# A change to a kernel

A Trainium2 kernel in Tile. Each change is traced through the code before it is run; then its result is given, and at the end why.

## The inputs

From the reference program:

~~~python
kernel_name = 'mk_xattn_ffn_d2_seqx_r8_3b5448'
~~~

The reference program's inputs, by name, type and shape:

~~~text
x: float32 [4, 256, 512]
ctx_4096: float32 [4, 1601, 512]
L0_xattn_Wq_d: float32 [512, 64]
L0_xattn_W_qk: float32 [64, 512]
L0_xattn_Wkv_d: float32 [512, 32]
L0_xattn_Wv_u: float32 [32, 512]
L0_ffn_weight_q: int32 [512, 512]
L0_ffn_scale: float32 [512, 4]
L0_ffn_zero_point: float32 [512, 4]
L0_ffn_bias: float32 [512]
L1_xattn_Wq: float32 [1536, 512]
L1_xattn_Wk: float32 [384, 512]
L1_xattn_Wv: float32 [384, 512]
L1_xattn_Wo: float32 [512, 1536]
L1_ffn_W: float32 [512, 512]
L1_ffn_b: float32 [512]
L1_ffn_A: float32 [512, 32]
L1_ffn_Bmat: float32 [32, 512]
L1_ffn_LiMEs: float32 [8, 32]
~~~

## The kernel

This version passes the check below. Lines that stand in the diff are not repeated here, as marked.

~~~python
import math
from contextlib import ExitStack
import concourse.bass as bass
import concourse.tile as tile
from concourse import bass_isa, mybir
from concourse._compat import with_exitstack
from concourse.masks import make_identity
F32 = mybir.dt.float32
I32 = mybir.dt.int32
AF = mybir.ActivationFunctionType
ALU = mybir.AluOpType
AX = mybir.AxisListType
P = 128
B, T, D = 4, 256, 512
S = 1601
NQ = T // P
NC = D // P
NT = B * NQ
LN_EPS = 1e-5
H0, L0 = 16, 32
LQ = 64
H1, KV, HD = 16, 4, 96
G = H1 // KV
S1 = T + S
R, E = 32, 8
LORA_SCALE = 16.0 / R
GATE_EPS = 1e-6
def splits(n, size):
    return [(a, min(size, n - a)) for a in range(0, n, size)]
@with_exitstack
def xattn_ffn_x2_kernel(
    ctx: ExitStack,
    tc: tile.TileContext,
    x: bass.AP,
    ctxT: bass.AP,
    wq_d: bass.AP,
    w_qk: bass.AP,
    wkv_d: bass.AP,
    wv_u: bass.AP,
    w0qT: bass.AP,
    scaleT: bass.AP,
    zeroT: bass.AP,
    b0: bass.AP,
    wqT: bass.AP,
    wkT: bass.AP,
    wvT: bass.AP,
    woT: bass.AP,
    w1T: bass.AP,
    b1: bass.AP,
    a_lo: bass.AP,
    b_lo: bass.AP,
    limes: bass.AP,
    limesT: bass.AP,
    out: bass.AP,
):
    nc = tc.nc
    const = ctx.enter_context(tc.tile_pool(name="const", bufs=1))
    big = ctx.enter_context(tc.tile_pool(name="big", bufs=1))
    work = ctx.enter_context(tc.tile_pool(name="work", bufs=2))
    small = ctx.enter_context(tc.tile_pool(name="small", bufs=4))
    psum = ctx.enter_context(
# ... lines 62 to 86 stand in the diff
        for c in range(NC):
            nc.sync.dma_start(out=t[:, c, :], in_=ctxT[b, c * P : (c + 1) * P, :])
        return t
    load_x(0)
    wq_d_sb = const.tile([P, NC, LQ], F32, name="wq_d_sb")
    nc.sync.dma_start(out=wq_d_sb, in_=wq_d.rearrange("(c p) n -> p c n", p=P))
    w_qk_sb = const.tile([LQ, H0, 4, L0], F32, name="w_qk_sb")
    for r in range(4):
        nc.sync.dma_start(
            out=w_qk_sb[:, :, r, :], in_=w_qk.rearrange("q (h l) -> q h l", l=L0)
        )
# ... lines 98 to 124 stand in the diff
        t = const.tile([P, k, n], F32, name=name)
# ... lines 126 to 135 stand in the diff
    nc.sync.dma_start(out=b_rows[0:R, :], in_=b_lo)
    nc.sync.dma_start(out=b_rows[R : R + 1, :], in_=b1)
    limesT_sb = const.tile([R, E], F32, name="limesT_sb")
    nc.sync.dma_start(out=limesT_sb, in_=limesT)
    limes_bd = const.tile([B * E, B, R], F32, name="limes_bd")
    nc.gpsimd.memset(limes_bd, 0.0)
    for b in range(B):
        nc.sync.dma_start(out=limes_bd[b * E : (b + 1) * E, b, :], in_=limes)
    zT = const.tile([R + 1, B * T], F32, name="zT")
# ... lines 145 to 151 stand in the diff
            nc.vector.bn_stats(st, xs[b * NQ + q])
            nc.vector.bn_aggr(mv[:, q, :], st)
        rstd = small.tile([P, NQ], F32, tag="rstd", name=f"rstd_{name}")
        nc.vector.tensor_scalar(rstd, mv[:, :, 1], LN_EPS, None, ALU.add)
        nc.gpsimd.tensor_tensor(rstd, rstd, neg_half, ALU.pow)
        for q in range(NQ):
            xn = ptile(f"xn_{name}_{q}")
            nc.vector.tensor_scalar(
                xn,
                xs[b * NQ + q],
                mv[:, q, 0:1],
                rstd[:, q : q + 1],
                ALU.subtract,
                ALU.mult,
            )
            tp = aux_psum(f"xn_tp_{name}_{q}")
            for c in range(NC):
                nc.tensor.transpose(
                    tp[:, c * P : (c + 1) * P], xn[:, c * P : (c + 1) * P], ident
                )
            nc.any.tensor_copy(
                xnT[:, :, q * P : (q + 1) * P],
# ... lines 174 to 240 stand in the diff
            nc.tensor.matmul(
                ps[:LQ, :T],
                lhsT=wq_d_sb[:, c, :],
                rhs=xnT[:, c, :],
                start=(c == 0),
                stop=(c == NC - 1),
# ... lines 247 to 277 stand in the diff
                ps = aux_psum(f"q0_ps_{b}_{hg}_{i}")
                for j in range(2):
                    h = hg * 4 + i * 2 + j
                    nc.tensor.matmul(
                        ps[:, j * T : (j + 1) * T],
                        lhsT=w_qk_sb[:, h, :, :].rearrange("q r l -> q (r l)"),
                        rhs=cqT,
# ... lines 285 to 323 stand in the diff
                    ps,
# ... lines 325 to 425 stand in the diff
    def l1_ffn(b):
        xnT = layernorm_T(b, f"f1_{b}")
        ps = aux_psum(f"z_ps_{b}")
        for c in range(NC):
            nc.tensor.matmul(
                ps[:R, :T],
                lhsT=a_sb[:, c, :],
                rhs=xnT[:, c, :],
                start=(c == 0),
                stop=(c == NC - 1),
            )
        nc.any.tensor_copy(zT[:R, b * T : (b + 1) * T], ps[:R, :T])
        ps = aux_psum(f"g_ps_{b}")
        for c in range(NC):
            nc.tensor.matmul(
                ps[:, :E],
                lhsT=xnT[:, c, 1:T:2],
                rhs=w1T_sb[:, c, :E],
                start=(c == 0),
                stop=False,
            )
        nc.tensor.matmul(
            ps[:, :E],
            lhsT=ones[R : R + 1, :],
            rhs=b_rows[R : R + 1, :E],
            start=False,
            stop=True,
        )
        nc.vector.tensor_copy(gate[:, 0, b, :], ps[:, :E])
        ps = aux_psum(f"d_ps_{b}")
        nc.tensor.matmul(
            ps[:, :E],
            lhsT=zT[:R, b * T + 1 : (b + 1) * T : 2],
            rhs=limesT_sb,
            start=True,
            stop=True,
        )
        nc.vector.tensor_copy(gate[:, 1, b, :], ps[:, :E])
        for q in range(NQ):
            ps = aux_psum(f"f1_ps_{b}_{q}")
            for c in range(NC):
                nc.tensor.matmul(
                    ps,
                    lhsT=xnT[:, c, q * P : (q + 1) * P],
                    rhs=w1T_sb[:, c, :],
                    start=(c == 0),
                    stop=(c == NC - 1),
                )
            xt = xs[b * NQ + q]
            nc.vector.tensor_tensor(xt, xt, ps, ALU.add)
    for b in range(B):
# ... lines 477 to 486 stand in the diff
    nc.gpsimd.partition_all_reduce(top, peak, P, bass_isa.ReduceOp.max)
    inv = small.tile([P, 2], F32, tag="inv", bufs=1, name="inv")
    nc.vector.tensor_scalar(inv, top, GATE_EPS, None, ALU.max)
    nc.vector.reciprocal(inv, inv)
    nc.vector.tensor_scalar(inv, inv, 0.5, None, ALU.mult)
    def gtile(name):
        return small.tile([P, B, E], F32, tag=name, bufs=1, name=name)
    def gcol(name):
        return small.tile([P, B], F32, tag=name, bufs=1, name=name)
    def wide(col):
        return col[:, :, None].to_broadcast([P, B, E])
    logits = gtile("logits")
    nc.vector.tensor_scalar(logits, gate[:, 0], inv[:, 0:1], None, ALU.mult)
    nc.vector.scalar_tensor_tensor(
        logits, gate[:, 1], inv[:, 1:2], logits, ALU.mult, ALU.add
    )
    lmax = gcol("lmax")
    nc.vector.tensor_reduce(lmax, logits, AX.X, ALU.max)
    nc.vector.tensor_tensor(logits, logits, wide(lmax), ALU.subtract)
    probs = gtile("probs")
    nc.scalar.activation(probs, logits, AF.Exp)
    psums = gcol("psums")
    nc.vector.tensor_reduce(psums, probs, AX.X, ALU.add)
    nc.vector.reciprocal(psums, psums)
    nc.vector.tensor_tensor(probs, probs, wide(psums), ALU.mult)
    ranked = gtile("ranked")
    for b in range(B):
        nc.vector.max(ranked[:, b, :], probs[:, b, :])
    sig = gtile("sig")
    nc.vector.tensor_tensor(
        sig, probs, ranked[:, :, 1:2].to_broadcast([P, B, E]), ALU.subtract
    )
    nc.scalar.activation(sig, sig, AF.Exp, scale=-2.0)
    nc.vector.tensor_scalar(sig, sig, 1.0, None, ALU.add)
    nc.vector.reciprocal(sig, sig)
    nc.vector.tensor_tensor(probs, probs, sig, ALU.mult)
    wsums = gcol("wsums")
    nc.vector.tensor_reduce(wsums, probs, AX.X, ALU.add)
    nc.vector.tensor_scalar(wsums, wsums, 1e-9, None, ALU.add)
    nc.vector.reciprocal(wsums, wsums)
    wts = ptile("wts")
    nc.gpsimd.memset(wts[:, :P], 0.0)
    nc.vector.tensor_tensor(
        wts[:, : B * E].rearrange("p (b e) -> p b e", b=B),
        probs,
        wide(wsums),
        ALU.mult,
# ... lines 534 to 540 stand in the diff
        nc.tensor.matmul(
            mix[:R, b * P : (b + 1) * P],
            lhsT=limes_bd[:, b, :],
            rhs=wtsT[: B * E, :P],
            start=True,
            stop=True,
        )
    pairs = zT[:R, :].rearrange("r (a s) -> r a s", s=2)
    nc.vector.scalar_tensor_tensor(
        pairs,
        pairs,
        LORA_SCALE,
        mix[:R, :, None].to_broadcast([R, B * P, 2]),
        ALU.mult,
        ALU.mult,
    )
    for t in range(NT):
        ps = aux_psum(f"out_ps_{t}")
        nc.tensor.matmul(
            ps,
            lhsT=zT[:, t * P : (t + 1) * P],
            rhs=b_rows[: R + 1, :],
# ... lines 563 to 570 stand in the diff
    import concourse.bacc as bacc
    from concourse.bass_utils import run_bass_kernel_spmd
    a = {k: np.asarray(v) for k, v in inputs.items()}
    ins = [
        ("x", a["x"].reshape(B * T, D)),
        ("ctxT", a["ctx_4096"].transpose(0, 2, 1)),
        ("wq_d", a["L0_xattn_Wq_d"]),
        ("w_qk", a["L0_xattn_W_qk"]),
        ("wkv_d", a["L0_xattn_Wkv_d"]),
        ("wv_u", a["L0_xattn_Wv_u"]),
        ("w0qT", a["L0_ffn_weight_q"].T),
        ("scaleT", a["L0_ffn_scale"].T),
        ("zeroT", a["L0_ffn_zero_point"].T),
        ("b0", a["L0_ffn_bias"].reshape(1, D)),
        ("wqT", a["L1_xattn_Wq"].T),
        ("wkT", a["L1_xattn_Wk"].T),
        ("wvT", a["L1_xattn_Wv"].T),
        ("woT", a["L1_xattn_Wo"].T),
        ("w1T", a["L1_ffn_W"].T),
        ("b1", a["L1_ffn_b"].reshape(1, D)),
        ("a_lo", a["L1_ffn_A"]),
        ("b_lo", a["L1_ffn_Bmat"]),
        ("limes", a["L1_ffn_LiMEs"]),
        ("limesT", a["L1_ffn_LiMEs"].T),
    ]
    nc = bacc.Bacc("TRN2", target_bir_lowering=False, num_devices=1)
    arrays, args = {}, []
    for name, v in ins:
        v = np.ascontiguousarray(v)
        arrays[f"in_{name}"] = v
        dt = mybir.dt.from_np(v.dtype)
        args.append(nc.dram_tensor(f"in_{name}", v.shape, dt, kind="ExternalInput").ap())
    args.append(nc.dram_tensor("out_0", (B * T, D), F32, kind="ExternalOutput").ap())
    with tile.TileContext(nc) as tc:
        xattn_ffn_x2_kernel(tc, *args)
    r = run_bass_kernel_spmd(nc, [arrays], core_ids=[0])
    return r.results[0]["out_0"].reshape(B, T, D)
~~~

## The check

Each version is built for the chip and then run in the instruction-level simulator with its race detector on. The run must end, and the outputs must be finite and agree with the reference within bounds. A version can fail by a data race, a semaphore race, a deadlock, NaN or inf, wrong values, a read of memory that it has not written, or a refusal by the build. The simulator fills memory that was never written with NaN and refuses most reads of bytes that still belong to an earlier tile. Tile gives a tile its slot at its first write; tiles of one tag take their slots in the order in which the code first writes them, while other ready work may be reordered; a deadlock over slots is found when the kernel is built.

## Change 1, to the kernel above

~~~diff
--- before.py
+++ after.py
@@ -62,25 +62,25 @@
         tc.tile_pool(name="psum", bufs=1, space=bass.MemoryType.PSUM)
     )
     def ptile(name):
-        return work.tile([P, 512], F32, tag="p", bufs=6, name=name)
-    def ttile(name):
-        return work.tile([P, 512], F32, tag="pt", bufs=5, name=name)
+        return work.tile([P, 512], F32, tag="p", bufs=2, name=name)
     def s_psum(name):
-        return psum.tile([P, 512], F32, tag="s", bufs=5, name=name)
+        return psum.tile([P, 4, T], F32, tag="s", bufs=2, name=name)
+    def o_psum(name):
+        return psum.tile([P, T], F32, tag="o", bufs=2, name=name)
     def aux_psum(name):
         return psum.tile([P, 512], F32, tag="aux", bufs=2, name=name)
-    def av_psum(name):
-        return psum.tile([P, 512], F32, tag="av", bufs=1, name=name)
     ident = const.tile([P, P], F32, name="ident")
     make_identity(nc, ident)
     ones = const.tile([P, P], F32, name="ones")
     nc.gpsimd.memset(ones, 1.0)
     neg_half = const.tile([P, NQ], F32, name="neg_half")
     nc.gpsimd.memset(neg_half, -0.5)
-    xs = [const.tile([P, D], F32, name=f"x_{t}") for t in range(NT)]
+    xs = {}
+    held = tc.dram_tile([NT * P, D], F32, name="held")
     def load_x(b):
         for q in range(NQ):
             t = b * NQ + q
+            xs[t] = work.tile([P, D], F32, tag="x", bufs=2 * NQ, name=f"x_{t}")
             nc.sync.dma_start(out=xs[t], in_=x[t * P : (t + 1) * P, :])
     def load_ctx(b):
         t = big.tile([P, NC, S], F32, tag="ctxT", name=f"ctxT_{b}")
@@ -98,27 +98,28 @@
     wkv_d_sb = const.tile([P, NC, L0], F32, name="wkv_d_sb")
     nc.sync.dma_start(out=wkv_d_sb, in_=wkv_d.rearrange("(c p) n -> p c n", p=P))
     first_ctx = load_ctx(0)
-    wv_bd = const.tile([P, 4, P], F32, name="wv_bd")
-    nc.gpsimd.memset(wv_bd, 0.0)
-    for j in range(4):
+    wv_h = const.tile([P, H0, 33], F32, name="wv_h")
+    nc.gpsimd.memset(wv_h, 0.0)
+    for r in (0, 64):
         nc.sync.dma_start(
-            out=wv_bd[j * L0 : (j + 1) * L0, :, j * 32 : (j + 1) * 32],
-            in_=wv_u.rearrange("l (g j d) -> l g j d", j=4, d=32)[:, :, j, :],
-        )
-    b_rows = const.tile([65, D], F32, name="b_rows")
-    nc.sync.dma_start(out=b_rows[64:65, :], in_=b0)
+            out=wv_h[r : r + L0, :, 0:32], in_=wv_u.rearrange("l (h d) -> l h d", d=32)
+        )
+        nc.gpsimd.memset(wv_h[r + 32 : r + 33, :, 32:33], 1.0)
+    b_rows = const.tile([R + 1, D], F32, name="b_rows")
+    b0_sb = const.tile([P, D], F32, name="b0_sb")
+    nc.sync.dma_start(out=b0_sb, in_=b0.to_broadcast([P, D]))
     w0T = const.tile([P, NC, D], F32, name="w0T")
     for c in range(NC):
-        raw = work.tile([P, 512], I32, tag="p", bufs=6, name=f"w0_raw_{c}")
+        raw = work.tile([P, 512], I32, tag="S", bufs=7, name=f"w0_raw_{c}")
         nc.sync.dma_start(out=raw, in_=w0qT[c * P : (c + 1) * P, :])
-        zb = ttile(f"w0_zero_{c}")
+        zb = ptile(f"w0_zero_{c}")
         nc.sync.dma_start(out=zb, in_=zeroT[c : c + 1, :].to_broadcast([P, D]))
-        sb = ttile(f"w0_scale_{c}")
+        sb = ptile(f"w0_scale_{c}")
         nc.sync.dma_start(out=sb, in_=scaleT[c : c + 1, :].to_broadcast([P, D]))
-        wf = ptile(f"w0_float_{c}")
+        wf = w0T[:, c, :]
         nc.vector.tensor_copy(wf, raw)
         nc.gpsimd.tensor_tensor(wf, wf, zb, ALU.subtract)
-        nc.gpsimd.tensor_tensor(w0T[:, c, :], wf, sb, ALU.mult)
+        nc.gpsimd.tensor_tensor(wf, wf, sb, ALU.mult)
     def load_weight(src, name):
         n = src.shape[1]
         k = src.shape[0] // P
@@ -126,10 +127,8 @@
         for c in range(k):
             nc.sync.dma_start(out=t[:, c, :], in_=src[c * P : (c + 1) * P, :])
         return t
+    wvT_sb = load_weight(wvT, "wvT_sb")
     wkT_sb = load_weight(wkT, "wkT_sb")
-    wqT_sb = load_weight(wqT, "wqT_sb")
-    wvT_sb = load_weight(wvT, "wvT_sb")
-    woT_sb = load_weight(woT, "woT_sb")
     w1T_sb = load_weight(w1T, "w1T_sb")
     a_sb = const.tile([P, NC, R], F32, name="a_sb")
     nc.sync.dma_start(out=a_sb, in_=a_lo.rearrange("(c p) r -> p c r", p=P))
@@ -145,7 +144,7 @@
     nc.gpsimd.memset(zT[R : R + 1, :], 1.0)
     gate = const.tile([P, 2, B, E], F32, name="gate")
     def layernorm_T(b, name):
-        xnT = work.tile([P, NC, T], F32, tag="xnT", bufs=1, name=f"xnT_{name}")
+        xnT = work.tile([P, NC, T], F32, tag="xnT", bufs=2, name=f"xnT_{name}")
         mv = small.tile([P, NQ, 2], F32, tag="mv", name=f"mv_{name}")
         for q in range(NQ):
             st = small.tile([P, 6], F32, tag="st", name=f"st_{name}_{q}")
@@ -174,67 +173,80 @@
                 tp.rearrange("p (c t) -> p c t", c=NC),
             )
         return xnT
-    def attend(name, nkeys, scores, values, width, av, slot, sums, head):
-        chunks = splits(nkeys, 512)
-        mx = small.tile([P, len(chunks)], F32, tag="mx", name=f"mx_{name}")
-        pss = []
-        for c, (k0, n) in enumerate(chunks):
-            ps = s_psum(f"s_{name}_{c}")
-            scores(ps, c, k0, n)
-            nc.vector.tensor_reduce(mx[:, c : c + 1], ps[:, :n], AX.X, ALU.max)
-            pss.append(ps)
-        nm = small.tile([P, 1], F32, tag="nm", name=f"nm_{name}")
-        nc.vector.tensor_reduce(nm, mx, AX.X, ALU.max, negate=True)
-        last = (nkeys - 1) // P
-        for c, (k0, n) in enumerate(chunks):
-            pe = ptile(f"p_{name}_{c}")
-            nc.scalar.activation(
-                pe[:, :n], pss[c][:, :n], AF.Exp, bias=nm, accum_out=sums[:, head, c : c + 1]
-            )
-            tp = aux_psum(f"tp_{name}_{c}")
-            pt = ttile(f"pt_{name}_{c}")
-            tiles = splits(n, P)
-            for i, (a, w) in enumerate(tiles):
-                nc.tensor.transpose(
-                    tp[:w, i * P : (i + 1) * P], pe[:, a : a + w], ident
-                )
-            full = n // P
-            if full:
-                nc.any.tensor_copy(pt[:, : full * P], tp[:, : full * P])
-            if n % P:
-                w = n % P
-                cols = slice(full * P, (full + 1) * P)
-                nc.any.tensor_copy(pt[:w, cols], tp[:w, cols])
-            for i, (a, w) in enumerate(tiles):
-                k = k0 // P + i
-                nc.tensor.matmul(
-                    av[:, slot * width : (slot + 1) * width],
-                    lhsT=pt[:w, i * P : (i + 1) * P],
-                    rhs=values(k, w),
-                    start=(k == 0),
-                    stop=(k == last),
-                )
-    def normalised(name, av, sums, nheads, width):
-        den = small.tile([P, nheads], F32, tag="den", name=f"den_{name}")
-        nc.vector.tensor_reduce(den, sums, AX.X, ALU.add)
-        nc.vector.reciprocal(den, den)
-        o = ptile(f"o_{name}")
-        n = nheads * width
-        nc.vector.tensor_tensor(
-            o[:, :n].rearrange("p (h d) -> p h d", h=nheads),
-            av[:, :n].rearrange("p (h d) -> p h d", h=nheads),
-            den[:, :, None].to_broadcast([P, nheads, width]),
-            ALU.mult,
-        )
-        tp = aux_psum(f"o_tp_{name}")
-        for i in range(n // P):
+    def softmax_T(name, groups, scores, scale):
+        tiles = []
+        mx = work.tile([P, 2, T], F32, tag="mx", bufs=2, name=f"mx_{name}")
+        for g, n in enumerate(groups):
+            ps = scores(g)
+            st = work.tile([P, 4, T], F32, tag="S", bufs=7, name=f"S_{name}_{g}")
+            nc.scalar.copy(st[:, :n, :], ps[:, :n, :])
+            if g == 0:
+                nc.vector.tensor_tensor(mx, st[:, 0:2, :], st[:, 2:4, :], ALU.max)
+            else:
+                for a, w in splits(n, 2):
+                    nc.vector.tensor_tensor(
+                        mx[:, :w, :], mx[:, :w, :], st[:, a : a + w, :], ALU.max
+                    )
+            tiles.append(st)
+        nc.vector.tensor_tensor(mx[:, 0, :], mx[:, 0, :], mx[:, 1, :], ALU.max)
+        tp = aux_psum(f"mxT_{name}")
+        for q in range(NQ):
             nc.tensor.transpose(
-                tp[:, i * P : (i + 1) * P], o[:, i * P : (i + 1) * P], ident
-            )
-        oT = ttile(f"oT_{name}")
-        nc.any.tensor_copy(oT[:, :n], tp[:, :n])
-        return oT
-    def l0_attention(b, cT):
+                tp[:, q * P : (q + 1) * P], mx[:, 0, q * P : (q + 1) * P], ident
+            )
+        m = small.tile([P, NQ], F32, tag="m", name=f"m_{name}")
+        nc.vector.tensor_reduce(
+            m, tp[:, :T].rearrange("p (q k) -> p q k", q=NQ), AX.X, ALU.max
+        )
+        tp = aux_psum(f"mB_ps_{name}")
+        for q in range(NQ):
+            nc.tensor.transpose(
+                tp[:, q * P : (q + 1) * P], m[:, q : q + 1].to_broadcast([P, P]), ident
+            )
+        mb = work.tile([P, T], F32, tag="mB", bufs=2, name=f"mB_{name}")
+        nc.vector.tensor_copy(mb, tp[:, :T])
+        for st, n in zip(tiles, groups):
+            nc.vector.tensor_tensor(
+                st[:, :n, :],
+                st[:, :n, :],
+                mb[:, None, :].to_broadcast([P, n, T]),
+                ALU.subtract,
+            )
+            nc.scalar.activation(st[:, :n, :], st[:, :n, :], AF.Exp, scale=scale)
+        return tiles
+    FULL = S // P
+    DUP = (FULL + 1) * P - S
+    ctx_at = [t * P for t in range(FULL)] + [S - P]
+    NK0 = FULL + 1
+    def l0_latents(b, cT):
+        ps = aux_psum(f"ckv_ps_{b}")
+        ckvT = work.tile([P, 4, P], F32, tag="ckvT", bufs=1, name=f"ckvT_{b}")
+        for r in range(4):
+            for s in range(4):
+                t = 4 * s + r
+                if t >= NK0:
+                    continue
+                for c in range(NC):
+                    nc.tensor.matmul(
+                        ps[r * L0 : (r + 1) * L0, s * P : (s + 1) * P],
+                        lhsT=wkv_d_sb[:, c, :],
+                        rhs=cT[:, c, ctx_at[t] : ctx_at[t] + P],
+                        start=(c == 0),
+                        stop=(c == NC - 1),
+                    )
+        flat = ckvT.rearrange("p s k -> p (s k)")
+        nc.gpsimd.memset(ckvT[:, 3, :], 0.0)
+        nc.any.tensor_copy(flat[:, : 3 * P], ps[:, : 3 * P])
+        nc.any.tensor_copy(flat[0:L0, 3 * P :], ps[0:L0, 3 * P :])
+        ps = aux_psum(f"ckv_tp_{b}")
+        for s in range(4):
+            nc.tensor.transpose(ps[:, s * P : (s + 1) * P], ckvT[:, s, :], ident)
+        ckv = work.tile([P, 16, 2, L0], F32, tag="ckv", bufs=1, name=f"ckv_{b}")
+        nc.gpsimd.memset(ckv[:, :, 1, :], 1.0)
+        nc.any.tensor_copy(ckv[:, :, 0, :], ps.rearrange("p (t l) -> p t l", l=L0))
+        nc.gpsimd.memset(ckv[0:DUP, FULL, :, :], 0.0)
+        return ckvT, ckv
+    def l0_attention(b, ckvT, ckv):
         xnT = layernorm_T(b, f"a0_{b}")
         ps = aux_psum(f"cq_ps_{b}")
         for c in range(NC):
@@ -247,31 +259,13 @@
             )
         cqT = work.tile([LQ, T], F32, tag="cqT", bufs=1, name=f"cqT_{b}")
         nc.any.tensor_copy(cqT, ps[:LQ, :T])
-        keys = splits(S, 512)
-        ps = aux_psum(f"ckv_ps_{b}")
-        for r, (k0, n) in enumerate(keys):
-            for c in range(NC):
-                nc.tensor.matmul(
-                    ps[r * L0 : (r + 1) * L0, :n],
-                    lhsT=wkv_d_sb[:, c, :],
-                    rhs=cT[:, c, k0 : k0 + n],
-                    start=(c == 0),
-                    stop=(c == NC - 1),
-                )
-        ckvT = work.tile([P, 512], F32, tag="ckvT", bufs=1, name=f"ckvT_{b}")
-        rest = keys[-1][1]
-        nc.gpsimd.memset(ckvT[96:P, :], 0.0)
-        nc.any.tensor_copy(ckvT[0:96, :], ps[0:96, :])
-        nc.any.tensor_copy(ckvT[96:P, :rest], ps[96:P, :rest])
-        ps = aux_psum(f"ckv_tp_{b}")
-        for j in range(4):
-            nc.tensor.transpose(
-                ps[:, j * P : (j + 1) * P], ckvT[:, j * P : (j + 1) * P], ident
-            )
-        ckv = work.tile([P, 4, 4, L0], F32, tag="ckv", bufs=1, name=f"ckv_{b}")
-        nc.any.tensor_copy(ckv.rearrange("p j r l -> p (j r l)"), ps)
-        def values(k, w):
-            return ckv[:w, k % 4, k // 4, :]
+        def tile_of(g, j):
+            return 4 * (2 * (g // 2) + j % 2) + 2 * (g % 2) + j // 2
+        groups = [4, 4, 4, 2]
+        order = [[tile_of(g, j) for j in range(4)] for g in range(3)]
+        order[2] = [8, 12, 9]
+        order.append([10, 11])
+        groups = [4, 4, 3, 2]
         for hg in range(4):
             qr = work.tile([P, 4, T], F32, tag="q", bufs=2, name=f"q0_{b}_{hg}")
             for i in range(2):
@@ -285,39 +279,74 @@
                         start=True,
                         stop=True,
                     )
-                nc.vector.tensor_scalar(
-                    qr[:, 2 * i : 2 * i + 2, :].rearrange("p j t -> p (j t)"),
-                    ps,
-                    1.0 / math.sqrt(L0),
-                    None,
-                    ALU.mult,
+                nc.any.tensor_copy(
+                    qr[:, 2 * i : 2 * i + 2, :].rearrange("p j t -> p (j t)"), ps
                 )
+            oTs = []
+            for j in range(4):
+                h = hg * 4 + j
+                pss = {}
+                def scores(g):
+                    if g % 2 == 0:
+                        for e in (g, g + 1):
+                            pss[e] = s_psum(f"s0_{b}_{h}_{e}")
+                        for s in (2 * (g // 2), 2 * (g // 2) + 1):
+                            for r in range(4):
+                                t = 4 * s + r
+                                if t >= NK0:
+                                    continue
+                                e = g + r // 2
+                                rows = slice(r * L0, (r + 1) * L0)
+                                nc.tensor.matmul(
+                                    pss[e][:, order[e].index(t), :],
+                                    lhsT=ckvT[rows, s, :],
+                                    rhs=qr[rows, j, :],
+                                    start=True,
+                                    stop=True,
+                                )
+                    return pss[g]
+                tiles = softmax_T(f"0_{b}_{h}", groups, scores, 1.0 / math.sqrt(L0))
+                po = o_psum(f"o0_{b}_{h}")
+                for par in range(2):
+                    run = [(e, i) for e in range(4) for i in range(groups[e])]
+                    run = [(e, i) for e, i in run if order[e][i] % 2 == par]
+                    for k, (e, i) in enumerate(run):
+                        nc.tensor.matmul(
+                            po[64 * par : 64 * par + 64, :],
+                            lhsT=ckv[:, order[e][i], :, :].rearrange("p o l -> p (o l)"),
+                            rhs=tiles[e][:, i, :],
+                            start=(k == 0),
+                            stop=(k == len(run) - 1),
+                        )
+                oT = work.tile([P, T], F32, tag="oT0", bufs=4, name=f"oT0_{b}_{h}")
+                nc.any.tensor_copy(oT, po)
+                oTs.append(oT)
             for q in range(NQ):
-                av = av_psum(f"av0_{b}_{hg}_{q}")
-                sums = small.tile([P, 4, 4], F32, tag="sums", name=f"sum0_{b}_{hg}_{q}")
+                ps = aux_psum(f"vu_ps_{b}_{hg}_{q}")
                 for j in range(4):
-                    def scores(ps, c, k0, n):
-                        rows = slice(c * L0, (c + 1) * L0)
-                        nc.tensor.matmul(
-                            ps[:, :n],
-                            lhsT=qr[rows, j, q * P : (q + 1) * P],
-                            rhs=ckvT[rows, :n],
-                            start=True,
-                            stop=True,
-                        )
-                    attend(
-                        f"0_{b}_{hg}_{q}_{j}", S, scores, values, L0, av, j, sums, j
+                    nc.tensor.matmul(
+                        ps[:, j * 33 : (j + 1) * 33],
+                        lhsT=oTs[j][:, q * P : (q + 1) * P],
+                        rhs=wv_h[:, hg * 4 + j, :],
+                        start=True,
+                        stop=True,
                     )
-                oT = normalised(f"0_{b}_{hg}_{q}", av, sums, 4, L0)
-                ps = aux_psum(f"vu_ps_{b}_{hg}_{q}")
-                nc.tensor.matmul(
-                    ps[:, :P], lhsT=oT[:, :P], rhs=wv_bd[:, hg, :], start=True, stop=True
+                ov = ps[:, : 4 * 33].rearrange("p (h d) -> p h d", h=4)
+                den = small.tile([P, 4], F32, tag="den", name=f"den_{b}_{hg}_{q}")
+                nc.vector.reciprocal(den, ov[:, :, 32])
+                o = small.tile([P, 4, 32], F32, tag="o0", bufs=1, name=f"o0n_{b}_{hg}_{q}")
+                nc.vector.tensor_tensor(
+                    o, ov[:, :, 0:32], den[:, :, None].to_broadcast([P, 4, 32]), ALU.mult
                 )
                 xt = xs[b * NQ + q][:, hg * P : (hg + 1) * P]
-                nc.vector.tensor_tensor(xt, xt, ps[:, :P], ALU.add)
+                nc.gpsimd.tensor_tensor(
+                    xt, xt, o.rearrange("p h d -> p (h d)"), ALU.add
+                )
     def l0_ffn(b):
         xnT = layernorm_T(b, f"f0_{b}")
         for q in range(NQ):
+            xt = xs[b * NQ + q]
+            nc.gpsimd.tensor_tensor(xt, xt, b0_sb, ALU.add)
             ps = aux_psum(f"f0_ps_{b}_{q}")
             for c in range(NC):
                 nc.tensor.matmul(
@@ -325,101 +354,127 @@
                     lhsT=xnT[:, c, q * P : (q + 1) * P],
                     rhs=w0T[:, c, :],
                     start=(c == 0),
-                    stop=False,
+                    stop=(c == NC - 1),
                 )
+            nc.vector.tensor_tensor(xt, xt, ps, ALU.add)
+    NK1 = NK0 + NQ
+    VW = HD + 1
+    def new_v(b):
+        v = work.tile([P, NK1, KV, VW], F32, tag="v", bufs=1, name=f"v_{b}")
+        nc.gpsimd.memset(v[:, :, :, HD:VW], 1.0)
+        return v
+    def values(b, v, t, src, a):
+        ps = aux_psum(f"v_ps_{b}_{t}")
+        for c in range(NC):
             nc.tensor.matmul(
-                ps, lhsT=ones[64:65, :], rhs=b_rows[64:65, :], start=False, stop=True
-            )
-            xt = xs[b * NQ + q]
-            nc.vector.tensor_tensor(xt, xt, ps, ALU.add)
-    def l1_attention(b, cT):
+                ps[:, : KV * HD],
+                lhsT=src[:, c, a : a + P],
+                rhs=wvT_sb[:, c, :],
+                start=(c == 0),
+                stop=(c == NC - 1),
+            )
+        nc.any.tensor_copy(
+            v[:, t, :, 0:HD], ps[:, : KV * HD].rearrange("p (k d) -> p k d", k=KV)
+        )
+        if t == FULL:
+            nc.gpsimd.memset(v[0:DUP, t, :, :], 0.0)
+    def new_keys(b, kv):
+        return work.tile([HD, S1], F32, tag="kT", bufs=2, name=f"kT_{b}_{kv}")
+    def keys(b, kv, kT, src, a, w, at):
+        ps = aux_psum(f"k_ps_{b}_{kv}_{at}")
+        for c in range(NC):
+            nc.tensor.matmul(
+                ps[:HD, :w],
+                lhsT=wkT_sb[:, c, kv * HD : (kv + 1) * HD],
+                rhs=src[:, c, a : a + w],
+                start=(c == 0),
+                stop=(c == NC - 1),
+            )
+        nc.any.tensor_copy(kT[:, at : at + w], ps[:HD, :w])
+    def ctx_keys(b, kv, cT):
+        kT = new_keys(b, kv)
+        for a, w in splits(S, 512):
+            keys(b, kv, kT, cT, a, w, a)
+        return kT
+    def l1_attention(b, cT, v, kTs):
         xnT = layernorm_T(b, f"a1_{b}")
-        tiles = [(xnT, a, w) for a, w in splits(T, P)]
-        tiles += [(cT, a, w) for a, w in splits(S, P)]
-        NK = len(tiles)
+        for q in range(NQ):
+            values(b, v, NK0 + q, xnT, q * P)
+        key_at = ctx_at + [S + q * P for q in range(NQ)]
+        groups = [4, 4, 4, 3]
         for kv in range(KV):
-            cols = slice(kv * HD, (kv + 1) * HD)
-            kT = work.tile([HD, S1], F32, tag="kT", bufs=2, name=f"kT_{b}_{kv}")
-            runs = [(xnT, 0, T, 0)] + [(cT, a, w, T + a) for a, w in splits(S, 512)]
-            for src, a, w, at in runs:
-                ps = aux_psum(f"k_ps_{b}_{kv}_{at}")
-                for c in range(NC):
-                    nc.tensor.matmul(
-                        ps[:HD, :w],
-                        lhsT=wkT_sb[:, c, cols],
-                        rhs=src[:, c, a : a + w],
-                        start=(c == 0),
-                        stop=(c == NC - 1),
-                    )
-                nc.any.tensor_copy(kT[:, at : at + w], ps[:HD, :w])
+            wq = work.tile([P, NC, G * HD], F32, tag="wq", bufs=1, name=f"wq_{b}_{kv}")
+            nc.sync.dma_start(
+                out=wq,
+                in_=wqT.rearrange("(c p) n -> p c n", p=P)[
+                    :, :, kv * G * HD : (kv + 1) * G * HD
+                ],
+            )
+            wo = work.tile([HD, G, D], F32, tag="wo", bufs=1, name=f"wo_{b}_{kv}")
+            nc.sync.dma_start(
+                out=wo,
+                in_=woT[kv * G * HD : (kv + 1) * G * HD, :].rearrange(
+                    "(g d) n -> d g n", d=HD
+                ),
+            )
+            kT = kTs[kv] if kv < len(kTs) else ctx_keys(b, kv, cT)
+            keys(b, kv, kT, xnT, 0, T, S)
             qT = work.tile([HD, G, T], F32, tag="q", bufs=2, name=f"q1_{b}_{kv}")
             for i in range(G // 2):
                 ps = aux_psum(f"q1_ps_{b}_{kv}_{i}")
                 for j in range(2):
-                    h = kv * G + 2 * i + j
+                    g = 2 * i + j
                     for c in range(NC):
                         nc.tensor.matmul(
                             ps[:HD, j * T : (j + 1) * T],
-                            lhsT=wqT_sb[:, c, h * HD : (h + 1) * HD],
+                            lhsT=wq[:, c, g * HD : (g + 1) * HD],
                             rhs=xnT[:, c, :],
                             start=(c == 0),
                             stop=(c == NC - 1),
                         )
-                nc.vector.tensor_scalar(
+                nc.any.tensor_copy(
                     qT[:, 2 * i : 2 * i + 2, :].rearrange("p j t -> p (j t)"),
                     ps[:HD, :],
-                    1.0 / math.sqrt(HD),
-                    None,
-                    ALU.mult,
                 )
-            v = work.tile([P, NK, HD], F32, tag="v", bufs=2, name=f"v_{b}_{kv}")
-            for k0 in range(0, NK, 5):
-                ps = aux_psum(f"v_ps_{b}_{kv}_{k0}")
-                for i in range(5):
-                    src, a, w = tiles[k0 + i]
-                    for c in range(NC):
+            oT = work.tile([HD, G, T], F32, tag="oT1", bufs=1, name=f"oT1_{b}_{kv}")
+            for g in range(G):
+                name = f"1_{b}_{kv}_{g}"
+                def scores(e):
+                    ps = s_psum(f"s{name}_{e}")
+                    for i in range(groups[e]):
+                        a = key_at[4 * e + i]
                         nc.tensor.matmul(
-                            ps[:w, i * HD : (i + 1) * HD],
-                            lhsT=src[:, c, a : a + w],
-                            rhs=wvT_sb[:, c, cols],
-                            start=(c == 0),
-                            stop=(c == NC - 1),
-                        )
-                full = 5 if k0 + 5 < NK else 4
-                nc.any.tensor_copy(
-                    v[:, k0 : k0 + full, :].rearrange("p k d -> p (k d)"),
-                    ps[:, : full * HD],
-                )
-                if full < 5:
-                    w = tiles[-1][2]
-                    nc.any.tensor_copy(v[:w, NK - 1, :], ps[:w, full * HD : 5 * HD])
-            def values(k, w):
-                return v[:w, k, :]
-            for q in range(NQ):
-                av = av_psum(f"av1_{b}_{kv}_{q}")
-                sums = small.tile([P, 4, 4], F32, tag="sums", name=f"sum1_{b}_{kv}_{q}")
-                for g in range(G):
-                    def scores(ps, c, k0, n):
-                        nc.tensor.matmul(
-                            ps[:, :n],
-                            lhsT=qT[:, g, q * P : (q + 1) * P],
-                            rhs=kT[:, k0 : k0 + n],
+                            ps[:, i, :],
+                            lhsT=kT[:, a : a + P],
+                            rhs=qT[:, g, :],
                             start=True,
                             stop=True,
                         )
-                    attend(
-                        f"1_{b}_{kv}_{q}_{g}", S1, scores, values, HD, av, g, sums, g
+                    return ps
+                tiles = softmax_T(name, groups, scores, 1.0 / math.sqrt(HD))
+                po = o_psum(f"o{name}")
+                for t in range(NK1):
+                    nc.tensor.matmul(
+                        po[:VW, :],
+                        lhsT=v[:, t, kv, :],
+                        rhs=tiles[t // 4][:, t % 4, :],
+                        start=(t == 0),
+                        stop=(t == NK1 - 1),
                     )
-                oT = normalised(f"1_{b}_{kv}_{q}", av, sums, G, HD)
+                rr = small.tile([P, T], F32, tag="rr", bufs=1, name=f"rr{name}")
+                nc.vector.reciprocal(rr[HD:VW, :], po[HD:VW, :])
+                rb = small.tile([HD, T], F32, tag="rb", bufs=1, name=f"rb{name}")
+                nc.gpsimd.partition_broadcast(rb, rr[HD:VW, :], HD)
+                nc.vector.tensor_tensor(oT[:, g, :], po[:HD, :], rb, ALU.mult)
+            for q in range(NQ):
                 ps = aux_psum(f"wo_ps_{b}_{kv}_{q}")
-                n = G * HD // P
-                for i in range(n):
+                for g in range(G):
                     nc.tensor.matmul(
                         ps,
-                        lhsT=oT[:, i * P : (i + 1) * P],
-                        rhs=woT_sb[:, kv * n + i, :],
-                        start=(i == 0),
-                        stop=(i == n - 1),
+                        lhsT=oT[:, g, q * P : (q + 1) * P],
+                        rhs=wo[:, g, :],
+                        start=(g == 0),
+                        stop=(g == G - 1),
                     )
                 xt = xs[b * NQ + q]
                 nc.vector.tensor_tensor(xt, xt, ps, ALU.add)
@@ -477,10 +532,17 @@
         if b:
             load_x(b)
         cT = load_ctx(b) if b else first_ctx
-        l0_attention(b, cT)
+        ckvT, ckv = l0_latents(b, cT)
+        l0_attention(b, ckvT, ckv)
+        v = new_v(b)
+        for t in range(NK0):
+            values(b, v, t, cT, ctx_at[t])
+        kTs = [ctx_keys(b, kv, cT) for kv in range(2)]
         l0_ffn(b)
-        l1_attention(b, cT)
+        l1_attention(b, cT, v, kTs)
         l1_ffn(b)
+        for t in range(b * NQ, (b + 1) * NQ):
+            nc.sync.dma_start(out=held[t * P : (t + 1) * P, :], in_=xs[t])
     peak = small.tile([P, 2], F32, tag="peak", bufs=1, name="peak")
     nc.vector.tensor_reduce(peak, gate, AX.XY, ALU.max, apply_absolute_value=True)
     top = small.tile([P, 2], F32, tag="top", bufs=1, name="top")
@@ -534,7 +596,7 @@
     )
     ps = aux_psum("wts_tp")
     nc.tensor.transpose(ps[:, :P], wts[:, :P], ident)
-    wtsT = ttile("wtsT")
+    wtsT = ptile("wtsT")
     nc.vector.tensor_copy(wtsT[: B * E, :P], ps[: B * E, :P])
     mix = aux_psum("mix")
     for b in range(B):
@@ -563,8 +625,9 @@
             start=True,
             stop=True,
         )
-        y = ptile(f"y_{t}")
-        nc.vector.tensor_tensor(y, xs[t], ps, ALU.add)
+        y = work.tile([P, D], F32, tag="x", bufs=2 * NQ, name=f"y_{t}")
+        nc.sync.dma_start(out=y, in_=held[t * P : (t + 1) * P, :])
+        nc.vector.tensor_tensor(y, y, ps, ALU.add)
         nc.sync.dma_start(out=out[t * P : (t + 1) * P, :], in_=y)
 def kernel(**inputs):
     import numpy as np
~~~

### Trace

1. The diff, hunk by hunk.
- Pools: tag `p` falls to 2 bufs. PSUM becomes `s` [P,4,T]×2, `o` [P,T]×2, `aux`×2. `xs` moves to tag `x` (4 bufs), with DRAM tile `held`.
- Constants: `wv_h` [P,16,33], `b_rows` [33,D], `b0_sb`; the dequantisation runs in place in `w0T`, `raw` on tag `S`.
- `wqT_sb` and `woT_sb` are no longer resident.
- `xnT` gets 2 bufs.
- `softmax_T` and `l0_latents` replace `attend` and `normalised`: tags `mx`, `S`, `m`, `mB`, `ckvT`, `ckv`.
- Layer 0: `order`/`groups`, row-tiled score matmuls into `pss[e]`, `po` in two halves, `oT0`, `den`, `o0`.
- Layer 0 FFN bias on GpSimd; layer 1 with tags `v`, `kT`, `wq`, `wo`, `oT1`, `rr`, `rb`.
- Main loop: early `values` and `ctx_keys`, spill to `held`.
- Tail: `wtsT` on `p`, `y` on `x`, reloaded from `held`.

2. PSUM space. An `s` tile is 4×256×4 = 4096 B, two banks; two bufs take 4. `o` is 1024 B padded to a bank, 2 banks. `aux` takes 2. The total is 8 of 8. In an `s` tile, slots 0,1 lie in the first bank and slots 2,3 in the second.

3. SBUF, bytes per partition, each tile rounded up to 32.
- const: ident 512, ones 512, neg_half 32, wq_d 1024, w_qk 8192, wkv_d 512, wv_h 2112, b_rows 2048, b0_sb 2048, w0T 8192, wvT 6144, wkT 6144, w1T 8192, a_sb 512, limesT 32, limes_bd 512, zT 4096, gate 256: 51072.
- big: 4×1601×4 = 25616, rounded 25632.
- work: p 4096, x 8192, S 28672, xnT 8192, mx 4096, mB 2048, ckvT 2048, ckv 4096, cqT 1024, q 8192, oT0 4096, v 23296, kT 2×7456 = 14912, wq 6144, wo 8192, oT1 4096: 131392.
- small: mv, st, rstd, m, den 128 each = 640; o0 512; rr 1024; rb 1024; peak, top, inv 96; four gtiles 512; three gcols 96: 3904.
The sum is 212000. The Trainium skill, "SBUF — State Buffer", gives about 208 KiB usable, which is 212992 B. The margin is under 1,000 B: it fits, narrowly.

4. Slots. Can a tag run dry? A head holds 4 `S` tiles of 7. `scores(0)` takes both `s` slots; `nc.scalar.copy` frees them in groups 0 and 1, before `scores(2)` writes the next two. `oT0` needs 4 and has 4. `kTs` holds both `kT` slots; kv=2 waits for kv=0's score matmuls, which stand earlier in the code. `zb` and `sb` fill the two `p` slots and are freed by the subtract and the multiply. Batch 2's `x` tiles wait for batch 0's store to `held`. No cycle forms.

5. Latents. `FULL`=12, `DUP`=13×128−1601=63, `ctx_at[12]`=1473, so rows 0..62 of tile 12 repeat keys 1473..1535. The matmuls fill `ps` columns 0..383 on all partitions and 384..511 on partitions 0..31 only. The two copies read exactly those ranges, and `memset(ckvT[:, 3, :], 0.0)` covers the rest. After the transposes, column s×128+r×32+l is tile t=4s+r, matching `ckv[:, t, 0, l]`. `memset(ckv[0:DUP, FULL, :, :], 0.0)` zeroes both the values and the ones of the repeated keys. These matmuls have K=128 and differ only in column tile.

6. Layer 0 score matmuls. `tile_of` gives `order[0]`=[0,4,1,5] and `order[1]`=[2,6,3,7]; the code sets `order[2]`=[8,12,9] and `order[3]`=[10,11]. Each matmul reads `ckvT[rows, s, :]` and `qr[rows, j, :]` with `rows` = 32r..32r+32, so r is the row tile. Do two row tiles ever write one bank?
- g=0: `pss[0]` first bank holds t=0,4 (r=0), second t=1,5 (r=1). `pss[1]` first bank holds t=2,6 (r=2), second t=3,7 (r=3). One row tile per bank.
- g=2, s=2: t=8 (r=0) goes to `pss[2]` slot 0, t=9 (r=1) to `pss[2]` slot 2, t=10 (r=2) to `pss[3]` slot 0, t=11 (r=3) to `pss[3]` slot 1. At s=3, t=12 (r=0) goes to `pss[2]` slot 1.
- t=10 writes bytes 0..1023 and t=11 bytes 1024..2047 of the first bank of `pss[3]`, both on all 128 partitions, from row tiles 64 and 96.

The two are neighbours on TensorE. Both have their operands ready and their slot granted by t=10, and they touch disjoint bytes, so no data dependency and no other engine's instruction lies between them. The Trainium skill, "TensorE: Matmul & The Clock Gate", states that matmuls on distinct row groups run concurrently, starting about 4 ns apart. The Trainium skill, "PSUM — Partial Sum Buffer", states that different row tiles may not access one bank at once, that software has to synchronise them, and that such writes raise the collision error. Tile gives two TensorE instructions queue order only. The removed `attend` gave each row tile `c` its own `s_psum` tile, and that separation is gone for this pair. The conflict stands at b=0, h=0 and at every later head.

7. Softmax. Group 0 has n=4, so `mx` is fully written. For n=3 the splits are (0,2),(2,1), and only `[:n]` slots are read. The transpose of the broadcast `m[:, q]` puts query j's maximum in column j of every partition. Raw scores minus the maximum pass through `Exp` with `scale`, so the argument is never positive.

8. Layer 0 output. `po[0:64]` accumulates the even tiles and `po[64:128]` the odd ones, in different quadrants with one `start` each. Rows 0..31 and 64..95 are latents, the others sums. `wv_h` carries `wv_u` on rows 0..31 and 64..95, and 1.0 at column 32 of rows 32 and 96, so column 32 is the whole denominator. The four 33-column matmuls each start and stop, with nothing accumulated. The GpSimd add reads `xt` and `o`, both in SBUF.

9. Layer 1. `key_at` has 15 entries and the groups sum to 15. The last slice ends at 1601+256 = 1857 = `S1`. `v` tiles 0..12 come from the context, 13..14 from `xnT`, column 96 from the memset, and tile 12 rows 0..62 are zeroed. All score matmuls use partitions 0..95, a single row position. `rr[96:97]` is written before `partition_broadcast` reads it; the Trainium skill does not say which source partitions that instruction accepts. `wo` row g×96+d matches `oT[:, g]`.

10. Tail and bias. `b0_sb` is added after the layernorm has read `xt`, a write-after-read that Tile orders. `held` is stored for all eight tiles before `y` reloads it. The behaviour of `tc.dram_tile` is not among the printed lines.

11. Weighing. Indices, coverage and slots close. A build refusal is possible, from the narrow margin or from the two new calls, but no printed line forces it. The fault the lines do show is t=10 and t=11 writing one bank of `pss[3]` from two row tiles with nothing between them, on every head from the first. The forecast is a PSUM bank conflict, reported as a data race.

Verdict before the run: it fails with a data race (chance of passing: 17 in 100).

### Result

The version failed with a data race.

~~~text
PsumBankConflict: PSUM bank conflict (core 0): PE WRITE(s0_0_0_3_304) and the earlier PE WRITE(s0_0_0_3_304) both use PSUM bank 4, partitions 0-31, and nothing orders them: the earlier instruction is PE instruction #84 and engine PE is only synchronized with PE instructions through #80. PSUM collision: two Tensor Engine matmuls from different row tiles (stationary operands at SBUF partitions 64 and 96, tiling mode 32x128) write the same PSUM bank quadrant (partitions 0-127 and 0-127) without ordering. The PE array runs different row tiles of one tiling mode concurrently; on trn2 this is NRT error 1004 (PSUM_COLLISION) at 4 or more fp32 columns per matmul and silently wrong sums at 1-2 columns.
Prior Instruction I-307 :  PE Matmult wait:S[Activation_49]>=10 out=[dt.float32@s0_0_0_3_304_set:[[1024, 128], [1, 256]]] in=[dt.float32@q0_0_0_276_set+65536:[[1024, 32], [1, 256]], dt.float32@ckvT_0_177_set+33024:[[512, 32], [1, 128]]] start_tensor_calc=True stop_tensor_calc=True tile_size=(32, 128) tile_position=(64, 0) 
Current Instruction I-308 :  PE Matmult out=[dt.float32@s0_0_0_3_304_set+256:[[1024, 128], [1, 256]]] in=[dt.float32@q0_0_0_276_set+98304:[[1024, 32], [1, 256]], dt.float32@ckvT_0_177_set+49408:[[512, 32], [1, 128]]] start_tensor_calc=True stop_tensor_calc=True tile_size=(32, 128) tile_position=(96, 0)  update:S[PE_49]+=2
~~~

## Trying a fix

Step 6 found this fault. The message's I-307 and I-308, on stationary partitions 64 and 96, are t=10 and t=11; offsets 0 and 256 of `s0_0_0_3_304` are slots 0 and 1 of bank 4. Tile t=11 needs slot 2.

~~~diff
--- before.py
+++ after.py
@@ -299,5 +299,5 @@
                                 rows = slice(r * L0, (r + 1) * L0)
                                 nc.tensor.matmul(
-                                    pss[e][:, order[e].index(t), :],
+                                    pss[e][:, order[e].index(t) * (2 if e == 3 else 1), :],
                                     lhsT=ckvT[rows, s, :],
                                     rhs=qr[rows, j, :],
@@ -305,5 +305,5 @@
                                     stop=True,
                                 )
-                    return pss[g]
+                    return pss[g][:, 0:4:2, :] if g == 3 else pss[g]
                 tiles = softmax_T(f"0_{b}_{h}", groups, scores, 1.0 / math.sqrt(L0))
                 po = o_psum(f"o0_{b}_{h}")
~~~

Tile t=10 now has the first bank of `pss[3]` and t=11 the second, so every bank of a layer 0 pair holds one row tile. The strided view gives the scalar copy two written slots, packed as `tiles[3]` expects; space and tile counts stay the same. The view itself is a small risk. Larger is what the early stop hid: `partition_broadcast` from partition 96, and the reload of `held`. Chance of passing: 77 in 100.

The patched version passed the check.

The pass confirms both hunks together: the stepped view was accepted, and neither `partition_broadcast` from partition 96 nor the reload of `held` brought a second fault. The patched version was not run on a chip. The patch cures the fault by placement. It adds no wait and gives up no part of the change; `pss[3]` only leaves slot 1 unused instead of slot 2. Slot 3 lies in the same second bank and would have parted the two row tiles as well, so t=11 needed the second bank and not slot 2 in particular.

## Why change 1 failed

The rule that decides the case stands on the PSUM page named in step 6, and the message agrees: different row tiles of one tiling mode may not write one bank and quadrant without synchronisation. Before the change, `attend` took a new `s_psum` tile for each chunk `c`, and so for each row tile. A chip would be harmed: that page gives error 1004 from 4 fp32 columns, and these matmuls write 256.

The trace in hindsight. The forecast was right, and step 6 decided it. The doubts of step 11 are settled: the failing version was built and ran, so the narrow margin and `tc.dram_tile` drew no refusal. The patched version keeps `partition_broadcast(rb, rr[HD:VW, :], HD)`, and the simulator accepted it. Step 3 took its limit from an approximate 208 KiB, and step 10 rested on `tc.dram_tile`, whose behaviour is not printed. The trace named no second fault, and the run of the patched version showed none.

To carry over. Where matmuls from different row tiles of the array, that is, with operands of fewer than 128 rows at different row positions, write PSUM, map every output to its 2 KiB bank and its 32-partition quadrants. Check that no bank and quadrant receives two row tiles of one tiling mode with nothing that orders them. Do it for the short last groups too, where a compacted index can move a slot into the neighbour's bank.
